# A change to a kernel

A Trainium2 kernel in Tile. Each change is traced through the code before it is run; then its result is given, and at the end why.

## The kernel

This version passes the check below. Parts that the changes do not touch are left out, as marked.

~~~python
from contextlib import ExitStack
import concourse.bass as bass
import concourse.tile as tile
from concourse import mybir
from concourse._compat import with_exitstack
from concourse.masks import make_identity
F32 = mybir.dt.float32
BF16 = mybir.dt.bfloat16
F16 = mybir.dt.float16
I32 = mybir.dt.int32
AF = mybir.ActivationFunctionType
OP = mybir.AluOpType
AX = mybir.AxisListType
P = 128
ALPHA = 0.2
EPS = 1e-5
TILES = 34
GT = 5
PITCH = 36
CHUNK = 18
RUN = 84
KC = 4
def bcast(ap, parts=P):
    return bass.AP(tensor=ap.tensor, offset=ap.offset, ap=[[0, parts], *[list(x) for x in ap.ap]])
@with_exitstack
def kernel_body(ctx: ExitStack, tc: tile.TileContext, x, src, dst, w_heads, b_heads, a_heads,
# ... lines 27 to 29 left out
    N, F = x.shape
    E = src.shape[0]
    H, D = b_heads.shape
    HD = H * D
    R1 = HD + H
    R2 = F + 1
    NE = w1.shape[0]
    KF = F // P
    KH = HD // P
    NB = -(-N // P)
    LAST = N - (NB - 1) * P
    EP = P - 1
    W = CHUNK * KC
    SEGS = -(-E // (EP * W))
    EC = SEGS * W
    FULL = E // EC
    REST = E - FULL * EC
    LO = 2 * W
    PG = 7
    assert P - 16 < FULL < EP and LO < REST and W * PG <= 512
    CAP = TILES * P
    PIT = PITCH * P
    SLOTS = NB * PIT
    assert 2 * NB <= P and RUN <= (PITCH - TILES - 1) * P
    CB = 7
    assert NB % CB == 0 and NB % PG == 0
    tiles = [TILES] * NB
    mean_tiles = (E - N) * LAST // N + LAST
    tiles[NB - 1] = min(TILES, -(-(mean_tiles + 256) // (P * GT)) * GT)
    RBL = 3
    NCH = -(-NB // RBL)
    ZROW = NB * P
    dram = ctx.enter_context(tc.tile_pool(name="dram", bufs=1, space=bass.MemoryType.DRAM))
    srt = dram.tile([2 * SLOTS + E + RUN, 1], F16, name="srt")
    srow = dram.tile([NB * PIT], BF16, name="srow")
    tab1 = dram.tile([NB * P + 1, R1], F32, name="tab1")
    ssrc1 = dram.tile([NB * P, H], F32, name="ssrc1")
    ssrc2 = dram.tile([NB * P, 1], F32, name="ssrc2")
    tab2 = dram.tile([NB * P + 1, R2], F32, name="tab2")
    const = ctx.enter_context(tc.tile_pool(name="const", bufs=1))
    banks = {}
    def psum_of(stage, es, **bufs):
        assert sum(bufs.values()) <= 8
        banks["pool"] = es.enter_context(tc.tile_pool(name=f"psum_{stage}", bufs=1, space=bass.MemoryType.PSUM))
        banks["bufs"] = bufs
    def bank(tag, name):
        return banks["pool"].tile([P, 512], F32, tag=tag, name=name, bufs=banks["bufs"][tag])
    ident = const.tile([P, P], F32, name="ident")
    make_identity(nc, ident)
    iota_n = const.tile([P, P], F32, name="iota_n")
    nc.gpsimd.iota(iota_n, pattern=[[1, P]], base=0, channel_multiplier=0, allow_small_or_imprecise_dtypes=True)
    iota_p = const.tile([P, 1], F32, name="iota_p")
    nc.gpsimd.iota(iota_p, pattern=[[0, 1]], base=0, channel_multiplier=1, allow_small_or_imprecise_dtypes=True)
    iota_e = const.tile([P, NE], F32, name="iota_e")
    nc.gpsimd.iota(iota_e, pattern=[[1, NE]], base=0, channel_multiplier=0, allow_small_or_imprecise_dtypes=True)
    zero = const.tile([1, R1], F32, name="zero")
    nc.vector.memset(zero, 0.0)
    nc.sync.dma_start(tab1[ZROW:, :], zero)
    nc.sync.dma_start(tab2[ZROW:, :], zero[:, :R2])
    dst_idx = [const.tile([P, RBL * PITCH], I32, name=f"dst_idx{c}") for c in range(NCH)]
    sloc = [const.tile([P, RBL * PITCH], F32, name=f"sloc{c}") for c in range(NCH)]
    over_i = const.tile([1, 1], I32, name="over_i")
    good = const.tile([P, 1], F32, name="good")
    far = const.tile([P, 2], I32, name="far")
    far_block = const.tile([P, 1], F32, name="far_block")
    far_good = const.tile([P, 1], F32, name="far_good")
    far_dst = const.tile([P, 1], I32, name="far_dst")
    far_src = const.tile([P, 1], I32, name="far_src")
    far_at = const.tile([P, NB], F32, name="far_at")
    s1 = const.tile([P, NB, H], F32, name="s1")
    s2 = const.tile([P, NB, 1], F32, name="s2")
    sel1 = const.tile([P, NB, 3, H], BF16, name="sel1")
    sel2 = const.tile([P, NB, 3, 1], BF16, name="sel2")
    def pieces(pool, to, of, k):
        left = pool.tile([P, NB, k], F32, name=f"left{k}")
        nc.vector.tensor_copy(to[:, :, 0, :], of)
        nc.vector.tensor_sub(left, of, to[:, :, 0, :])
        nc.vector.tensor_copy(to[:, :, 1, :], left)
        nc.vector.tensor_sub(left, left, to[:, :, 1, :])
        nc.vector.tensor_copy(to[:, :, 2, :], left)
    mid = ctx.enter_context(tc.tile_pool(name="mid_c", bufs=1))
    C2 = F + 2
    sort = ExitStack()
    psum_of("sort", sort, up=1, pos=1, run=1, pt=1, ph=2, pk=2)
    sp = sort.enter_context(tc.tile_pool(name="sort", bufs=1))
    sw = sort.enter_context(tc.tile_pool(name="sort_w", bufs=2))
    src_i = sp.tile([EP, EC], I32, name="src_i")
    dst_i = sp.tile([EP, EC], I32, name="dst_i")
    dig = sp.tile([EP, EC], F16, name="dig")
    kept = sp.tile([EP, 2, EC], F16, name="kept")
    tmp = sp.tile([EP, EC], I32, name="tmp")
    def load_edges(engine, to, of, lo, hi):
        rows = of[:FULL * EC].rearrange("(p c) -> p c", c=EC)
        for r0, r1 in ((0, P - 16), (P - 16, FULL)):
            engine.dma_start(to[r0:r1, lo:hi], rows[r0:r1, lo:hi])
        hi = min(hi, REST)
        engine.dma_start(to[FULL:FULL + 1, lo:hi], of[FULL * EC + lo:FULL * EC + hi].rearrange("(p c) -> p c", p=1))
    def blocks_of(lo, hi):
        nc.vector.tensor_single_scalar(tmp[:, lo:hi], src_i[:, lo:hi], 7, op=OP.logical_shift_right)
        if lo == 0:
            nc.vector.tensor_copy(dig[:, lo:hi], tmp[:, lo:hi])
        else:
            nc.scalar.copy(dig[:, lo:hi], tmp[:, lo:hi])
    def numbers_kept():
        nc.vector.tensor_scalar(src_i, src_i, P - 1, 3, op0=OP.bitwise_and, op1=OP.logical_shift_left)
        nc.vector.tensor_single_scalar(tmp, dst_i, 10, op=OP.logical_shift_right)
        nc.vector.scalar_tensor_tensor(kept[:, 0, :], src_i, 8.0, tmp, op0=OP.add, op1=OP.add)
        nc.vector.tensor_single_scalar(dst_i, dst_i, 1023, op=OP.bitwise_and)
        nc.scalar.copy(kept[:, 1, :], dst_i)
    block_no = sp.tile([EP, NB, KC], F16, name="block_no")
    place_no = sp.tile([EP, RUN, KC], F16, name="place_no")
    before = sp.tile([P, P], F16, name="before")
    eye = sp.tile([P, P], F16, name="eye")
    ones = sp.tile([P, P], F32, name="ones")
    none = sp.tile([P, NB * PITCH // 3], F16, name="none")
    B2 = 2 * NB
    whats = [sp.tile([EP, CHUNK * B2 + P - B2, KC], F16, name=f"what{i}") for i in range(2)]
    start = sp.tile([P, 1], F32, name="start")
    count = sp.tile([P, SEGS * KC], F16, name="count")
    end = sp.tile([P, 1 + SEGS * KC], F32, name="end")
    left = sp.tile([EP, EC], F16, name="left")
    seg = [{} for _ in range(SEGS)]
    def by_column(of, g):
        return of[:, g * W:(g + 1) * W].rearrange("p (j k) -> p j k", k=KC)
    def over(of, n):
        return of[:, :, None, :].to_broadcast([EP, CHUNK, n, KC])
    def each(of, n):
        return of[:, None, :, :].to_broadcast([EP, CHUNK, n, KC])
    def lefts(g0, g1):
        cols = slice(g0 * W, g1 * W)
        digs = dig[:, cols].rearrange("p (s j k) -> p s j k", j=CHUNK, k=KC)
        to = left[:, cols].rearrange("p (s j k) -> p s j k", j=CHUNK, k=KC)
        nc.vector.memset(left[:, cols], 0.0)
        for d in range(1, CHUNK):
            same = sw.tile([EP, 7, CHUNK - 1, KC], F16, name="same")[:, :g1 - g0, d - 1:, :]
            nc.vector.tensor_tensor(same, digs[:, :, d:, :], digs[:, :, :CHUNK - d, :], op=OP.is_equal)
            nc.vector.tensor_add(to[:, :, d:, :], to[:, :, d:, :], same)
    def rows_of_blocks(g):
        here = seg[g]["here"] = sw.tile([EP, CHUNK, NB, KC], F16, name="here", bufs=4)
        nc.vector.tensor_tensor(here, over(by_column(dig, g), NB), each(block_no, NB), op=OP.is_equal)
    def counts_before(g):
        here = seg[g]["here"]
        up_ps = bank("up", "up_ps")
        for j in range(CHUNK):
            nc.tensor.matmul(up_ps[:, :NB * KC], before[:EP, :], here[:, j].rearrange("p b k -> p (b k)"),
                             start=(j == 0), stop=(j == CHUNK - 1))
        up = seg[g]["up"] = sw.tile([P, NB, KC], F16, name="up", bufs=3)
        nc.scalar.copy(up.rearrange("p b k -> p (b k)"), up_ps[:, :NB * KC])
        for i in range(2):
            nc.sync.dma_start(count[i * NB:(i + 1) * NB, g * KC:(g + 1) * KC], up[EP:, :, :])
    def places_before(g):
        mine = seg[g]["mine"] = sw.tile([EP, CHUNK, NB, KC], F16, name="mine", bufs=2)
        nc.vector.tensor_mul(mine, seg[g]["here"], each(seg[g]["up"][:EP], NB))
    def places(g):
        mine = seg[g]["mine"]
        pos = seg[g]["pos"] = bank("pos", "pos")
        for b in range(0, NB, PG):
            nc.tensor.matmul(pos[:, :W * PG], eye[:EP, :], mine[:, :, b:b + PG, :], start=(b == 0), stop=(b == NB - PG))
    def both_sides(g):
        place = sw.tile([EP, W], F16, name="place")
        sums = sw.tile([EP, W], F32, name="sums")
# ... lines 191 to 194 left out
        slot = seg[g]["slot"] = sw.tile([EP, CHUNK, RUN, KC], F16, name="slot")
# ... lines 196 to 203 left out
        to = seg[g]["to"] = sw.tile([P, KC], I32, name="to", bufs=4)
        nc.vector.tensor_copy(to[:B2], end[:B2, c0:c0 + KC])
    def append(g):
        run_ps = bank("run", "run_ps")
        for k in range(KC):
            for j in range(CHUNK):
                nc.tensor.matmul(run_ps[:, k * RUN:(k + 1) * RUN], whats[g % 2][:, j * B2:j * B2 + P, k], seg[g]["slot"][:, j, :, k],
                                 start=(j == 0), stop=(j == CHUNK - 1))
        run = sw.tile([P, KC, RUN], F16, name="run", bufs=3)
        nc.scalar.copy(run[:B2].rearrange("p k r -> p (k r)"), run_ps[:B2, :KC * RUN])
        for k in range(KC):
            nc.gpsimd.indirect_dma_start(
                out=srt, out_offset=bass.IndirectOffsetOnAxis(ap=seg[g]["to"][:B2, k:k + 1], axis=0),
                in_=run[:B2, k, :], in_offset=None)
        seg[g] = None
    C1 = HD + 2 * H
    wt = sp.tile([P, KF, C1], F32, name="wt")
    bias = sp.tile([P, C1], F32, name="bias")
    BR = 65
    bias_b = sp.tile([P, C1], BF16, name="bias_b")
    bias3 = sp.tile([BR, C1], BF16, name="bias3")
    three = sp.tile([BR, P], BF16, name="three")
    a_s = [sp.tile([P, H, D], F32, name=f"a_{i}") for i in range(2)]
    chunks = {}
    blocks = {}
    def feature_weights():
        pr = sp.tile([P, H, D], F32, name="pr")
# ... lines 231 to 241 left out
    def load_x(c):
        xc = sw.tile([P, CB, F], F32, name="xc", bufs=2)
        c0 = c * CB
        full = min(CB, N // P - c0)
        if full < CB:
            nc.vector.memset(xc[:, full, :], 0.0)
            nc.sync.dma_start(xc[:LAST, full, :], x[(NB - 1) * P:, :])
        nc.sync.dma_start(xc[:, :full, :], x[c0 * P:(c0 + full) * P, :].rearrange("(b p) f -> p b f", p=P))
        chunks[c] = {"x": xc}
    def spread(c):
        st = sw.tile([P, CB, nc.vector.BN_STATS_DIM], F32, name="st")
        mv = chunks[c]["mv"] = sw.tile([P, CB, 2], F32, name="mv")
        for i in range(CB):
            nc.vector.bn_stats(st[:, i, :], chunks[c]["x"][:, i, :])
            nc.vector.bn_aggr(mv[:, i, :], st[:, i, :])
        rstd = chunks[c]["rstd"] = sw.tile([P, CB], F32, name="rstd")
        nc.vector.tensor_scalar_add(rstd, mv[:, :, 1], EPS)
        nc.scalar.activation(rstd, rstd, AF.Sqrt)
    def scales(c):
        rstd = chunks[c]["rstd"]
        nc.vector.reciprocal(rstd, rstd)
        shift = chunks[c]["shift"] = sw.tile([P, CB], F32, name="shift")
        nc.vector.scalar_tensor_tensor(shift, chunks[c]["mv"][:, :, 0], -1.0, rstd, op0=OP.mult, op1=OP.mult)
    def normed_x(b):
        c, i = chunks[b // CB], b % CB
        xn = blocks[b] = sw.tile([P, F], F32, name="xn", bufs=2)
        nc.scalar.activation(xn, c["x"][:, i, :], AF.Identity, scale=c["rstd"][:, i:i + 1], bias=c["shift"][:, i:i + 1])
    def turned_x(b):
        pt = bank("pt", "pt")
        for k in range(KF):
            nc.tensor.transpose(pt[:, k * P:(k + 1) * P], blocks[b][:, k * P:(k + 1) * P], ident)
        blocks[b] = pt
    def turned_copy(b):
        xt = sw.tile([P, KF, P], F32, name="xt", bufs=3)
        nc.scalar.copy(xt.rearrange("p k n -> p (k n)"), blocks[b][:, :F])
        blocks[b] = xt
    def products(b):
        ph = bank("ph", "ph")
        pk = bank("pk", "pk")
        for to, cols in ((ph, slice(0, HD)), (pk[:, :2 * H], slice(HD, C1))):
            for k in range(KF):
                nc.tensor.matmul(to, blocks[b][:, k, :], wt[:, k, cols], start=(k == 0), stop=False)
            nc.tensor.matmul(to, three, bias3[:, cols], start=False, stop=True)
        blocks[b] = ph, pk
    def table_rows(b):
        ph, pk = blocks.pop(b)
        row = sw.tile([P, C1], F32, name="row", bufs=2)
        nc.scalar.copy(row[:, HD:], pk[:, :2 * H])
        nc.scalar.copy(row[:, :HD], ph)
        nc.scalar.copy(s1[:, b, :], row[:, R1:])
        nc.sync.dma_start(tab1[b * P:(b + 1) * P, :], row[:, :R1])
    def tick(n):
        for stage, behind in ((table_rows, 4), (products, 3), (turned_copy, 2), (turned_x, 1), (normed_x, 0)):
            if 0 <= n - behind < NB:
                stage(n - behind)
        if (n + 3) % CB == 0 and n + 3 < NB:
            spread((n + 3) // CB)
        if (n + 1) % CB == 0 and n + 1 < NB:
            scales((n + 1) // CB)
            if (n + 1) // CB + 1 < NB // CB:
                load_x((n + 1) // CB + 1)
    gam = mid.tile([P, KH], F32, name="gam")
    bet = mid.tile([P, KH], F32, name="bet")
    wo = mid.tile([P, KH, C2], F32, name="wo")
    bo = mid.tile([P, C2], F32, name="bo")
    ao = sp.tile([P, 2, F], F32, name="ao")
    ones_m = sp.tile([P, P], F32, name="ones_m")
    def load_middle():
        with nc.allow_non_contiguous_dma(reason="a column of 128 features"):
            nc.sync.dma_start(gam, g_heads.rearrange("h d -> (h d)").rearrange("(k p) -> p k", p=P))
            nc.sync.dma_start(bet, beta_heads.rearrange("h d -> (h d)").rearrange("(k p) -> p k", p=P))
        nc.sync.dma_start(wo[:, :, :F], w_out.rearrange("(k p) n -> p k n", p=P))
        nc.sync.dma_start(bo[:, :F], bcast(b_out))
        nc.sync.dma_start(ao, bcast(a_out.rearrange("(s f) -> s f", s=2)))
    def middle_weights():
        pr = sp.tile([P, H, D], F32, name="pr").rearrange("p h d -> p (h d)")[:, :F]
        for i in range(2):
            for of in [wo[:, k, :] for k in range(KH)] + [bo]:
                nc.vector.scalar_tensor_tensor(pr, of[:, :F], 1.0, ao[:, 1 - i, :], op0=OP.mult, op1=OP.mult,
                                               accum_out=of[:, F + i:F + i + 1])
        pw = bank("ph", "pw")
        for k in range(KH):
            nc.tensor.matmul(pw[:, :C2], ones_m, wo[:, k, :], start=(k == 0), stop=(k == KH - 1))
        nc.vector.tensor_sub(bo, bo, pw[:, :C2])
    with tc.manual_schedule():
# ... lines 327 to 337 left out
        nc.gpsimd.iota(block_no, pattern=[[1, NB], [0, KC]], base=0, channel_multiplier=0,
                       allow_small_or_imprecise_dtypes=True)
        nc.gpsimd.iota(place_no, pattern=[[1, RUN], [0, KC]], base=0, channel_multiplier=0,
                       allow_small_or_imprecise_dtypes=True)
# ... lines 342 to 348 left out
        nc.vector.tensor_scalar(before, iota_n, iota_p, None, op0=OP.is_gt)
# ... lines 350 to 356 left out
        nc.vector.tensor_single_scalar(start, iota_p, float(NB), op=OP.is_ge)
        nc.vector.tensor_scalar_mul(start, start, float(SLOTS - NB * PIT))
        nc.vector.scalar_tensor_tensor(start, iota_p, float(PIT), start, op0=OP.mult, op1=OP.add)
        nc.vector.tensor_copy(end[:, :1], start)
        blocks_of(0, LO)
        stages = [(places_before, 2), (rows_of_blocks, 4), (append, 0), (counts_before, 3), (places, 2), (both_sides, 1)]
        FIRST = -4
# ... lines 364 to 379 left out
        most = sp.tile([P, 3], F32, name="most")
        cap = sp.tile([P, 1], F32, name="cap")
# ... lines 382 to 386 left out
        sums = sp.tile([P, 2, NB], F32, name="sums")
# ... lines 388 to 391 left out
        first = sp.tile([P, NB], F32, name="first")
# ... lines 393 to 395 left out
        own = sp.tile([P, NB], F32, name="own_far")
        nc.vector.tensor_scalar(own, up_to[:, NB:2 * NB], iota_p, None, op0=OP.is_gt)
        nc.vector.scalar_tensor_tensor(own, up_to[:, :NB], iota_p, own, op0=OP.is_le, op1=OP.mult)
        nc.vector.tensor_reduce(far_good, own, axis=AX.X, op=OP.add)
        at = sp.tile([P, 2], F32, name="at")
        picked = sp.tile([P, 2, NB], F32, name="picked")
        nc.vector.tensor_mul(picked[:, 0, :], own, first)
        nc.vector.tensor_mul(picked[:, 1, :], own, iota_n[:, :NB])
        nc.vector.tensor_reduce(at, picked, axis=AX.X, op=OP.add)
# ... lines 405 to 424 left out
    def read_back(pool, c):
        n = min(RBL, NB - c * RBL) * PITCH
        t0 = c * RBL * PIT
        got = pool.tile([P, 2, P], F16, name="got", bufs=2)
        for i in range(2):
            nc.sync.dma_start(got[:n, i, :], srt[i * SLOTS + t0:i * SLOTS + t0 + n * P, :].rearrange(
                "(t p) k -> t (p k)", p=P))
        yield
        num = pool.tile([P, P], I32, name="num")
        nc.vector.tensor_scalar_mul(num[:n], got[:n, 0, :], good[:n])
        own = pool.tile([P, P], I32, name="own")
        nc.vector.tensor_single_scalar(own[:n], num[:n], 3, op=OP.logical_shift_right)
        lf = pool.tile([P, P], F32, name="lf")
        nc.vector.tensor_scalar_add(lf[:n], own[:n], -1.0)
        nc.vector.tensor_single_scalar(num[:n], num[:n], 7, op=OP.bitwise_and)
        df = pool.tile([P, P], F32, name="df")
        nc.vector.scalar_tensor_tensor(df[:n], num[:n], 1024.0, got[:n, 1, :], op0=OP.mult, op1=OP.add)
        void = pool.tile([P, P], F32, name="void")
        nc.vector.tensor_single_scalar(void[:n], lf[:n], 0.0, op=OP.is_lt)
        nc.vector.scalar_tensor_tensor(df[:n], void[:n], float(2 * ZROW), df[:n], op0=OP.mult, op1=OP.add)
        nc.vector.tensor_scalar_min(df[:n], df[:n], float(ZROW))
        lb = pool.tile([P, P], BF16, name="lb", bufs=2)
        nc.vector.tensor_copy(lb[:n], lf[:n])
        pe = bank("mid", "pe")
        nc.tensor.transpose(pe[:, :n], df[:n, :], ident[:n, :n])
        nc.tensor.transpose(pe[:, P:P + n], lf[:n, :], ident[:n, :n])
        yield
        nc.sync.dma_start(srow[t0:t0 + n * P].rearrange("(t p) -> t p", p=P), lb[:n])
        nc.vector.tensor_copy(dst_idx[c][:, :n], pe[:, :n])
        nc.vector.tensor_copy(sloc[c][:, :n], pe[:, P:P + n])
    def read_far(pool):
        got = pool.tile([P, 2, 32], F16, name="got_far")
# ... lines 457 to 461 left out
        num = pool.tile([P, 2], I32, name="num_far")
# ... lines 463 to 465 left out
        f = pool.tile([P, 3], F32, name="f_far")
# ... lines 467 to 477 left out
    def edge_weights(pool, ee, sc):
        lr = pool.tile(list(sc.shape), F32, name="lr", bufs=2)
        nc.vector.scalar_tensor_tensor(lr, sc, ALPHA, sc, op0=OP.mult, op1=OP.max)
        nc.scalar.activation(ee, lr, AF.Exp, scale=-1.0)
    def edges(es, layer, table, sel, ssrc, k, width, block_done, more=None):
        row = width + k
        GB = 6 if k > 1 else 8
        RB = 6
        eb = es.enter_context(tc.tile_pool(name=f"edge_b{layer}", bufs=1))
        if k > 1:
            iota_ps = bank("iota", "iota_ps")
            nc.vector.tensor_copy(iota_ps[:, :P], iota_n)
        groups = [(b, g) for b in range(NB) for g in range(-(-tiles[b] // GT))]
        now = [{} for _ in groups]
        accs = {}
        def tile_of(n, name, shape, bufs, dtype=F32):
            now[n][name] = eb.tile(shape, dtype, name=name, bufs=bufs)
            return now[n][name]
        def where(n):
            b, g = groups[n]
            return b, b // RBL, (b % RBL) * PITCH + g * GT
        def size(n):
            b, g = groups[n]
            return min(GT, tiles[b] - g * GT)
        far_gt = eb.tile([P, row], F32, name="far_gt")
        far_ee = eb.tile([P, k], F32, name="far_ee")
        def far_messages():
# ... lines 505 to 507 left out
            ss = eb.tile([P, k], F32, name="far_ss")
# ... lines 509 to 516 left out
            nc.vector.tensor_add(ss, ss, far_gt[:, width:])
            edge_weights(eb, far_ee, ss)
            yield
            if k > 1:
                hv = far_gt[:, :width].rearrange("p (h d) -> p h d", h=k)
                nc.vector.tensor_mul(hv, hv, far_ee[:, :, None].to_broadcast([P, k, width // k]))
        def sources(n):
            b, g = groups[n]
            r0 = b * PIT + g * GT * P
            rb = tile_of(n, "rb", [P, GT * P], RB, BF16)
            nc.sync.dma_start(rb[:, :size(n) * P], bcast(srow[r0:r0 + size(n) * P]))
        def gather(n):
            b, c, t0 = where(n)
            gt = tile_of(n, "gt", [P, GT, row], GB)
            for j in range(size(n)):
                nc.gpsimd.indirect_dma_start(
                    out=gt[:, j, :], out_offset=None, in_=table,
                    in_offset=bass.IndirectOffsetOnAxis(ap=dst_idx[c][:, t0 + j:t0 + j + 1], axis=0))
        def one_hot(n):
            ot = tile_of(n, "ot", [P, GT * P], 3, BF16)
            cols = size(n) * P
            nc.vector.tensor_scalar(ot[:, :cols], now[n]["rb"][:, :cols], iota_p, None, op0=OP.is_equal)
        def source_sums(n):
            ot = now[n]["ot"]
            ps = now[n]["ps"] = bank("ps", "ps")
            for j in range(size(n)):
                nc.tensor.matmul(ps[:, j * 3 * k:(j + 1) * 3 * k], ot[:, j * P:(j + 1) * P],
                                 sel[:, groups[n][0]].rearrange("p t k -> p (t k)"), start=True, stop=True)
        def weigh(n):
            nt = size(n)
            ssum = eb.tile([P, GT, k], F32, name="ssum", bufs=2)[:, :nt]
            nc.vector.tensor_reduce(ssum, now[n]["ps"][:, :nt * 3 * k].rearrange("p (j t k) -> p j k t", j=nt, t=3),
                                    axis=AX.X, op=OP.add)
            nc.vector.tensor_add(ssum, ssum, now[n]["gt"][:, :nt, width:])
            if k > 1:
                ee = now[n]["ee"] = bank("ee", "ee")[:, :nt * k].rearrange("p (j k) -> p j k", j=nt)
            else:
                ee = tile_of(n, "ee", [P, GT, k], 3)[:, :nt]
            edge_weights(eb, ee, ssum)
        def messages(n):
            b, c, t0 = where(n)
            nt = size(n)
            gt, ee = now[n]["gt"][:, :nt], now[n]["ee"]
            hot = tile_of(n, "hot", [P, GT, P], 3)[:, :nt]
            sl = sloc[c][:, t0:t0 + nt]
            if k > 1:
                nc.vector.tensor_tensor(hot, iota_ps[:, None, :P].to_broadcast([P, nt, P]),
                                        sl[:, :, None].to_broadcast([P, nt, P]), op=OP.is_equal)
                msg = tile_of(n, "msg", [P, GT, width], 3)[:, :nt]
                nc.vector.tensor_mul(msg.rearrange("p j (h d) -> p j h d", h=k),
                                     gt[:, :, :width].rearrange("p j (h d) -> p j h d", h=k),
                                     ee[:, :, :, None].to_broadcast([P, nt, k, width // k]))
            else:
                now[n]["msg"] = gt
                for j in range(nt):
                    nc.vector.tensor_scalar(hot[:, j, :], iota_n, sl[:, j:j + 1], ee[:, j, :],
                                            op0=OP.is_equal, op1=OP.mult)
            if n + 1 == len(groups) or groups[n + 1][0] > b:
                far_hot = tile_of(n, "far_hot", [P, P], 2)
                nc.vector.tensor_scalar(far_hot, iota_n, far_at[:, b:b + 1], None if k > 1 else far_ee,
                                        op0=OP.is_equal, **({} if k > 1 else {"op1": OP.mult}))
        def add(n):
            b, g = groups[n]
            if g == 0:
                accs[b] = bank("acc", "acc")
            for j in range(size(n)):
                nc.tensor.matmul(accs[b][:, :width], now[n]["hot"][:, j, :], now[n]["msg"][:, j, :width],
                                 start=(g == 0 and j == 0), stop=False)
            last = "far_hot" in now[n]
            if last:
                nc.tensor.matmul(accs[b][:, :width], now[n]["far_hot"], far_gt[:, :width], start=False, stop=True)
            now[n] = None
            return b if last else None
        stages = [(weigh, 2), (messages, 1), (source_sums, 4), (add, 0), (one_hot, 5), (sources, 5 + RB), (gather, GB)]
        running = []
        t = -5 - RB
        with tc.manual_schedule():
            if layer == 1:
                for _ in read_back(eb, 0):
                    pass
                running.append((t, read_back(eb, 1)))
            running.append((-5, far_messages()))
            while t < len(groups) or running or (more and more(len(groups))):
                if layer == 1 and 0 <= t < len(groups) and t % (RBL * -(-TILES // GT)) == 0:
                    c = groups[t][0] // RBL + 2
                    if c < NCH:
                        running.append((t, read_back(eb, c)))
                for stage, ahead in stages:
                    if 0 <= t + ahead < len(groups):
                        b = stage(t + ahead)
                        if b is not None:
                            running.append((t + 2, block_done(b, accs.pop(b)[:, :width])))
                for of in list(running):
                    if of[0] <= t and next(of[1], True):
                        running.remove(of)
                if more and t < len(groups):
                    more()
                t += 1
    def every_edge(es, layer, table, ssrc, k, width):
        row = width + k
        rows = NB * P
        EP = 125
        EC = E // EP
        assert EP * EC == E
        gd = es.enter_context(tc.tile_pool(name=f"any_d{layer}", bufs=1, space=bass.MemoryType.DRAM))
        gc = es.enter_context(tc.tile_pool(name=f"any_c{layer}", bufs=1))
        gw = es.enter_context(tc.tile_pool(name=f"any_w{layer}", bufs=1))
        sums = gd.tile([rows + P, width], F32, name=f"sums{layer}")
        zeros = gc.tile([P, width], F32, name="zeros")
        nc.vector.memset(zeros, 0.0)
        for b in range(NB + 1):
            nc.sync.dma_start(sums[b * P:(b + 1) * P, :], zeros)
        lower = gc.tile([P, P], F32, name="lower")
        nc.vector.tensor_scalar(lower, iota_n, iota_p, None, op0=OP.is_lt)
        with tc.For_i(0, EC, 1) as i:
            si = gw.tile([EP, 1], I32, name="si")
            nc.sync.dma_start(si, src.rearrange("(p c) -> p c", p=EP)[:, bass.ds(i, 1)])
            di = gw.tile([EP, 1], I32, name="di")
            nc.sync.dma_start(di, dst.rearrange("(p c) -> p c", p=EP)[:, bass.ds(i, 1)])
            gt = gw.tile([EP, row], F32, name="gt_any")
            nc.gpsimd.indirect_dma_start(out=gt, out_offset=None, in_=table,
                                         in_offset=bass.IndirectOffsetOnAxis(ap=di, axis=0))
            sg = gw.tile([EP, k], F32, name="sg")
            nc.gpsimd.indirect_dma_start(out=sg, out_offset=None, in_=ssrc,
                                         in_offset=bass.IndirectOffsetOnAxis(ap=si, axis=0))
            nc.vector.tensor_add(sg, sg, gt[:, width:])
            ee = gw.tile([EP, k], F32, name="ee_any")
            edge_weights(gw, ee, sg)
            hv = gt[:, :width].rearrange("p (h d) -> p h d", h=k)
            nc.vector.tensor_mul(hv, hv, ee[:, :, None].to_broadcast([EP, k, width // k]))
            sf = gw.tile([EP, 1], F32, name="sf")
            nc.vector.tensor_copy(sf, si)
            wide = gw.tile([EP, P], F32, name="wide")
            nc.vector.tensor_copy(wide, sf.to_broadcast([EP, P]))
            pt = bank("pt", "pt_any")
            nc.tensor.transpose(pt[:, :EP], wide, ident[:EP, :EP])
            same = gw.tile([EP, EP], F32, name="same")
            nc.vector.tensor_scalar(same, pt[:EP, :EP], sf, None, op0=OP.is_equal)
            prev = gw.tile([EP, EP], F32, name="prev")
            nc.vector.tensor_mul(prev, same, lower[:EP, :EP])
            many = gw.tile([EP, 1], F32, name="many")
            nc.vector.tensor_reduce(many, prev, axis=AX.X, op=OP.max)
            to = gw.tile([EP, 1], F32, name="to")
            nc.vector.tensor_scalar(to, iota_p[:EP], float(rows), sf, op0=OP.add, op1=OP.subtract)
            nc.vector.scalar_tensor_tensor(to, to, many, sf, op0=OP.mult, op1=OP.add)
            ti = gw.tile([EP, 1], I32, name="ti")
            nc.vector.tensor_copy(ti, to)
            acc = bank("acc", "acc_any")
            nc.tensor.matmul(acc[:EP, :width], same, gt[:, :width], start=True, stop=True)
            old = gw.tile([EP, width], F32, name="old")
            nc.gpsimd.indirect_dma_start(out=old, out_offset=None, in_=sums,
                                         in_offset=bass.IndirectOffsetOnAxis(ap=ti, axis=0))
            nc.vector.tensor_add(old, old, acc[:EP, :width])
            nc.gpsimd.indirect_dma_start(out=sums, out_offset=bass.IndirectOffsetOnAxis(ap=ti, axis=0),
                                         in_=old, in_offset=None)
        return sums
    def middle(ms):
        mw = ms.enter_context(tc.tile_pool(name="mid_w", bufs=2))
        def block_done(b, acc):
            av = acc.rearrange("p (h d) -> p h d", h=H)
            mean = mw.tile([P, H], F32, name="mean")
            nc.vector.tensor_reduce(mean, av, axis=AX.X, op=OP.add)
            nc.vector.tensor_scalar_mul(mean, mean, 1.0 / D)
            hc = mw.tile([P, H, D], F32, name="hc")
            nc.vector.tensor_sub(hc, av, mean[:, :, None].to_broadcast([P, H, D]))
            sq = mw.tile([P, H, D], F32, name="sq")
            nc.scalar.activation(sq, hc, AF.Square)
            yield
            rs = mw.tile([P, H], F32, name="rs")
            nc.vector.tensor_reduce(rs, sq, axis=AX.X, op=OP.add)
            nc.vector.tensor_scalar(rs, rs, 1.0 / D, EPS, op0=OP.mult, op1=OP.add)
            nc.scalar.activation(rs, rs, AF.Sqrt)
            yield
            nc.vector.reciprocal(rs, rs)
            nc.vector.tensor_mul(hc, hc, rs[:, :, None].to_broadcast([P, H, D]))
            hf = hc.rearrange("p h d -> p (h d)")
            pt = bank("mid", "pt2")
            for k in range(KH):
                nc.tensor.transpose(pt[:, k * P:(k + 1) * P], hf[:, k * P:(k + 1) * P], ident)
            yield
            yield
            ht = mw.tile([P, KH, P], F32, name="ht")
            ex = mw.tile([P, KH, P], F32, name="ex")
            for k in range(KH):
                nc.scalar.activation(ht[:, k, :], pt[:, k * P:(k + 1) * P], AF.Relu, scale=gam[:, k:k + 1],
                                     bias=bet[:, k:k + 1])
                nc.scalar.activation(ex[:, k, :], pt[:, k * P:(k + 1) * P], AF.Exp, scale=gam[:, k:k + 1],
                                     bias=bet[:, k:k + 1])
            yield
            nc.vector.scalar_tensor_tensor(ht, ex, 1.0, ht, op0=OP.min, op1=OP.add)
            ph = bank("mid", "ph2")
            for k in range(KH):
                nc.tensor.matmul(ph[:, :C2], ht[:, k, :], wo[:, k, :], start=(k == 0), stop=(k == KH - 1))
            yield
            yield
            row = mw.tile([P, C2], F32, name="row2")
            nc.vector.tensor_add(row, ph[:, :C2], bo)
            nc.sync.dma_start(tab2[b * P:(b + 1) * P, :], row[:, :R2])
            with nc.allow_non_contiguous_dma(reason="one element of a node"):
                nc.sync.dma_start(ssrc2[b * P:(b + 1) * P, :], row[:, R2:])
            nc.vector.tensor_copy(s2[:, b, :], row[:, R2:])
        return block_done
    def tail(ts):
        BB = 4
        tp = ts.enter_context(tc.tile_pool(name="tok_c", bufs=1))
        tw = ts.enter_context(tc.tile_pool(name="tok_w", bufs=2))
        gam2 = tp.tile([P, F], F32, name="gam2")
        nc.scalar.dma_start(gam2, bcast(g_out))
        bet2 = tp.tile([P, F], F32, name="bet2")
        nc.scalar.dma_start(bet2, bcast(beta_out))
        rws = tp.tile([P, KF, NE], F32, name="rws")
        nc.scalar.dma_start(rws, router.rearrange("(k p) e -> p k e", p=P))
        w1s = tp.tile([P, NE, KF, F], F32, name="w1s")
        nc.scalar.dma_start(w1s, w1.rearrange("e (k p) n -> p e k n", p=P))
        b1s = tp.tile([P, NE, KF], F32, name="b1s")
        nc.scalar.dma_start(b1s, b1)
        b2s = tp.tile([NE, F], F32, name="b2s")
        nc.scalar.dma_start(b2s, b2)
        w2s = tp.tile([P, NE, KF, F], F32, name="w2s")
        for e in range(NE):
            nc.scalar.dma_start(w2s[:, e], w2[e].rearrange("(k p) n -> p k n", p=P))
        def load_x(c0):
            xq = tw.tile([P, BB, F], F32, name="xq", bufs=4)
            nb = min(BB, NB - c0)
            full = min(nb, N // P - c0)
            if full < nb:
                nc.vector.memset(xq[:, full, :], 0.0)
                nc.sync.dma_start(xq[:LAST, full, :], x[(NB - 1) * P:, :])
            if full:
                nc.sync.dma_start(xq[:, :full, :], x[c0 * P:(c0 + full) * P, :].rearrange("(b p) f -> p b f", p=P))
            return xq
        def scale_of(of):
            s6 = tw.tile([P, nc.vector.BN_STATS_DIM], F32, name="s6")
            m2 = tw.tile([P, 2], F32, name="m2")
            nc.vector.bn_stats(s6, of)
            nc.vector.bn_aggr(m2, s6)
            r = tw.tile([P, 1], F32, name="r")
            nc.vector.tensor_scalar_add(r, m2[:, 1:], EPS)
            nc.scalar.activation(r, r, AF.Sqrt)
            return m2, r
        def normed(to, of, m2, r):
            nc.vector.reciprocal(r, r)
            nc.vector.tensor_scalar(to, of, m2[:, 0:1], r, op0=OP.subtract, op1=OP.mult)
        state = {"next": load_x(0), "credit": 0.0}
        todo = []
        def block_done(b, acc):
            i = b % BB
            c0 = b - i
            nb = min(BB, NB - c0)
            if i == 0:
                while len(todo) > 1:
                    more(1)
                state["x"] = state["next"]
                if c0 + BB < NB:
                    state["next"] = load_x(c0 + BB)
                state["tokt"] = tw.tile([P, KF, BB * P], F32, name="tokt", bufs=3)
                state["logits"] = tw.tile([P, BB, NE], F32, name="logits", bufs=3)
            xq, tokt, logits = state["x"], state["tokt"], state["logits"]
            xc = xq[:, i, :]
            m2, r = scale_of(acc)
            yield
            hb = tw.tile([P, F], F32, name="hb")
            normed(hb, acc, m2, r)
            nc.vector.tensor_mul(hb, hb, gam2)
            nc.vector.tensor_add(hb, hb, bet2)
            ex = tw.tile([P, F], F32, name="ex2")
            nc.scalar.activation(ex, hb, AF.Exp)
            yield
            nc.vector.tensor_scalar(ex, ex, 1.0, -1.0, op0=OP.min, op1=OP.add)
            nc.vector.scalar_tensor_tensor(ex, hb, 0.0, ex, op0=OP.max, op1=OP.add)
            nc.vector.tensor_add(xc, xc, ex)
            m2, r = scale_of(xc)
            yield
            tok = tw.tile([P, F], F32, name="tok")
            normed(tok, xc, m2, r)
            nc.vector.tensor_add(xc, xc, tok)
            pt = bank("pt", "pt3")
            for k in range(KF):
                nc.tensor.transpose(pt[:, k * P:(k + 1) * P], tok[:, k * P:(k + 1) * P], ident)
            yield
            yield
            nc.scalar.copy(tokt[:, :, i * P:(i + 1) * P], pt[:, :F].rearrange("p (k n) -> p k n", k=KF))
            yield
            pl = bank("pt", "pl")
            for k in range(KF):
                nc.tensor.matmul(pl[:, :NE], tokt[:, k, i * P:(i + 1) * P], rws[:, k, :],
                                 start=(k == 0), stop=(k == KF - 1))
            yield
            yield
            nc.vector.tensor_copy(logits[:, i, :], pl[:, :NE])
            if i == nb - 1:
                comb = tw.tile([P, BB, NE], F32, name="comb", bufs=3)
                yield from routes(logits[:, :nb, :], nb, comb[:, :nb])
                todo.append(experts(c0, nb, xq, tokt, comb))
        def routes(logits, nb, comb):
            def over_experts(v):
                return v[:, :, None].to_broadcast([P, nb, NE])
            def scratch(name, *dims):
                return tw.tile([P, BB, *dims], F32, name=name)[:, :nb]
# ... lines 816 to 849 left out
        def experts(c0, nb, xq, tokt, comb):
            W = nb * P
            pairs = [(i, min(i + 2, nb)) for i in range(0, nb, 2)]
            ct = tw.tile([NE, BB * P], F32, name="ct")
            def combine():
                pc = bank("ffn", "pc")
                for i in range(nb):
                    nc.tensor.transpose(pc[:NE, i * P:(i + 1) * P], comb[:, i, :], ident)
                return lambda: nc.vector.tensor_copy(ct[:, :W], pc[:NE, :W])
            def biases(lo, hi):
                pb2 = bank("ffn", "pb2")
                for i in range(lo, hi):
                    nc.tensor.matmul(pb2[:, (i - lo) * F:(i - lo + 1) * F], ct[:, i * P:(i + 1) * P], b2s,
                                     start=True, stop=True)
                return lambda: nc.vector.tensor_add(
                    xq[:, lo:hi, :], xq[:, lo:hi, :], pb2[:, :(hi - lo) * F].rearrange("p (i f) -> p i f", f=F))
            def inner(e, f, h1):
                ph = bank("ffn", "ph3")
                for k in range(KF):
                    nc.tensor.matmul(ph[:, :W], w1s[:, e, k, f * P:(f + 1) * P], tokt[:, k, :W],
                                     start=(k == 0), stop=(k == KF - 1))
                return lambda: nc.scalar.activation(h1[:, f, :W], ph[:, :W], AF.Gelu, bias=b1s[:, e, f:f + 1])
            def outer(e, lo, hi, h1):
                py = bank("ffn", "py")
                for i in range(lo, hi):
                    for k in range(KF):
                        nc.tensor.matmul(py[:, (i - lo) * F:(i - lo + 1) * F], h1[:, k, i * P:(i + 1) * P],
                                         w2s[:, e, k, :], start=(k == 0), stop=(k == KF - 1))
                def take():
                    for i in range(lo, hi):
                        nc.vector.scalar_tensor_tensor(xq[:, i, :], py[:, (i - lo) * F:(i - lo + 1) * F],
                                                       comb[:, i, e:e + 1], xq[:, i, :], op0=OP.mult, op1=OP.add)
                return take
            def all_steps():
                yield combine()
                h1s = {}
                for e in range(NE + 1):
                    if e < NE:
                        h1s[e] = tw.tile([P, KF, BB * P], F32, name="h1")
                        for f in range(KF):
                            yield inner(e, f, h1s[e])
                    for lo, hi in pairs:
                        if e == 0:
                            yield biases(lo, hi)
                        else:
                            yield outer(e - 1, lo, hi, h1s[e - 1])
            behind = []
            todo_steps = all_steps()
            while True:
                if len(behind) > 1:
                    behind.pop(0)()
                take = next(todo_steps, None)
                if take is None:
                    break
                behind.append(take)
                yield True
            for take in behind:
                take()
                yield True
# ... lines 909 to 911 left out
            if nb:
                nc.sync.dma_start(out[c0 * P:(c0 + nb) * P, :].rearrange("(b p) f -> p b f", p=P), xq[:, :nb, :])
        def more(steps=None):
            if steps is None:
                state["credit"] = min(state["credit"] + 1.5, 2.0)
                steps = int(state["credit"])
                state["credit"] -= steps
            some = bool(todo)
            while todo and steps:
                if next(todo[0], None):
                    steps -= 1
                else:
                    todo.pop(0)
            return some
        return block_done, more
    with ExitStack() as es:
        psum_of("first", es, acc=2, ps=2, ee=2, mid=1, iota=1)
        edges(es, 1, tab1, sel1, ssrc1, H, HD, middle(es))
        pieces(es.enter_context(tc.tile_pool(name="sel2", bufs=1)), sel2, s2, 1)
    with ExitStack() as es:
        psum_of("second", es, acc=2, ps=2, ffn=3, pt=1)
        done, more = tail(es)
        edges(es, 2, tab2, sel2, ssrc2, 1, F, done, more)
    with tc.If(nc.values_load(over_i[:1, :1], min_val=0, max_val=1) > 0):
        with ExitStack() as es:
            psum_of("first_any", es, acc=2, pt=2, mid=1)
            sums = every_edge(es, 1, tab1, ssrc1, H, HD)
            done = middle(es)
            bw = es.enter_context(tc.tile_pool(name="back", bufs=2))
            for b in range(NB):
                got = bw.tile([P, HD], F32, name="got")
                nc.sync.dma_start(got, sums[b * P:(b + 1) * P, :])
                for _ in done(b, got):
                    pass
        with ExitStack() as es:
            psum_of("second_any", es, acc=1, pt=2, ffn=3)
            sums = every_edge(es, 2, tab2, ssrc2, 1, F)
            done, more = tail(es)
            bw = es.enter_context(tc.tile_pool(name="back2", bufs=2))
            for b in range(NB):
                got = bw.tile([P, F], F32, name="got2")
                nc.sync.dma_start(got, sums[b * P:(b + 1) * P, :])
                for _ in done(b, got):
                    pass
                more(NE * 64)
def kernel(**inputs):
# ... lines 958 to 961 left out
    H, D, F = a["L0_gnn_W_heads"].shape
    NE = a["L0_ffn_b1"].shape[0]
# ... lines 964 to 985 left out
    for name, v in laid.items():
        v = np.ascontiguousarray(v)
        arrays[f"in_{name}_dram"] = v
        args.append(nc.dram_tensor(f"in_{name}_dram", v.shape, mybir.dt.from_np(v.dtype), kind="ExternalInput").ap())
    args.append(nc.dram_tensor("out_dram", a["x"].shape, F32, kind="ExternalOutput").ap())
# ... lines 991 to 995 left out
~~~

## The check

Each version is built for the chip and then run in the instruction-level simulator with its race detector on. The run must end, and the outputs must be finite and agree with the reference within bounds. A version can fail by a data race, a semaphore race, a deadlock, NaN or inf, wrong values, a read of memory that it has not written, or a refusal by the build. The simulator fills memory that was never written with NaN and refuses most reads of bytes that still belong to an earlier tile. Tile gives a tile its slot at its first write; tiles of one tag take their slots in the order in which the code first writes them, while other ready work may be reordered; a deadlock over slots is found when the kernel is built. The race detector takes semaphore waits and drains, with what follows from them, as order. Queue order serves between TensorE's matmuls and transposes, except in the row-tile case below; on another engine it does not order a compute instruction's write after an earlier compute instruction's read, whatever the distance. It also counts as data races, when nothing orders them, two engines on one PSUM bank and 32-partition quadrant, reads included; two matmuls from different row tiles of one tiling mode into one bank and quadrant; and two Pool instructions in which different Q7 cores both read or both write the same 16 partitions, the cores being counted from each operand's start partition. A wait on an engine's compute instruction covers its earlier compute instructions. Most reads of SBUF or PSUM bytes last written under another tensor's name are refused, padding included.

## Change 1, to the kernel above

~~~diff
--- before.py
+++ after.py
@@ -8,6 +8,7 @@
 BF16 = mybir.dt.bfloat16
 F16 = mybir.dt.float16
 I32 = mybir.dt.int32
+U8 = mybir.dt.uint8
 AF = mybir.ActivationFunctionType
 OP = mybir.AluOpType
 AX = mybir.AxisListType
@@ -61,7 +62,7 @@
     ZROW = NB * P
     dram = ctx.enter_context(tc.tile_pool(name="dram", bufs=1, space=bass.MemoryType.DRAM))
     srt = dram.tile([2 * SLOTS + E + RUN, 1], F16, name="srt")
-    srow = dram.tile([NB * PIT], BF16, name="srow")
+    srow = dram.tile([NB * PIT], U8, name="srow")
     tab1 = dram.tile([NB * P + 1, R1], F32, name="tab1")
     ssrc1 = dram.tile([NB * P, H], F32, name="ssrc1")
     ssrc2 = dram.tile([NB * P, 1], F32, name="ssrc2")
@@ -80,6 +81,8 @@
     nc.gpsimd.iota(iota_n, pattern=[[1, P]], base=0, channel_multiplier=0, allow_small_or_imprecise_dtypes=True)
     iota_p = const.tile([P, 1], F32, name="iota_p")
     nc.gpsimd.iota(iota_p, pattern=[[0, 1]], base=0, channel_multiplier=1, allow_small_or_imprecise_dtypes=True)
+    iota_p1 = const.tile([P, 1], F32, name="iota_p1")
+    nc.gpsimd.iota(iota_p1, pattern=[[0, 1]], base=1, channel_multiplier=1, allow_small_or_imprecise_dtypes=True)
     iota_e = const.tile([P, NE], F32, name="iota_e")
     nc.gpsimd.iota(iota_e, pattern=[[1, NE]], base=0, channel_multiplier=0, allow_small_or_imprecise_dtypes=True)
     zero = const.tile([1, R1], F32, name="zero")
@@ -97,9 +100,7 @@
     far_src = const.tile([P, 1], I32, name="far_src")
     far_at = const.tile([P, NB], F32, name="far_at")
     s1 = const.tile([P, NB, H], F32, name="s1")
-    s2 = const.tile([P, NB, 1], F32, name="s2")
     sel1 = const.tile([P, NB, 3, H], BF16, name="sel1")
-    sel2 = const.tile([P, NB, 3, 1], BF16, name="sel2")
     def pieces(pool, to, of, k):
         left = pool.tile([P, NB, k], F32, name=f"left{k}")
         nc.vector.tensor_copy(to[:, :, 0, :], of)
@@ -443,8 +444,8 @@
         nc.vector.tensor_single_scalar(void[:n], lf[:n], 0.0, op=OP.is_lt)
         nc.vector.scalar_tensor_tensor(df[:n], void[:n], float(2 * ZROW), df[:n], op0=OP.mult, op1=OP.add)
         nc.vector.tensor_scalar_min(df[:n], df[:n], float(ZROW))
-        lb = pool.tile([P, P], BF16, name="lb", bufs=2)
-        nc.vector.tensor_copy(lb[:n], lf[:n])
+        lb = pool.tile([P, P], U8, name="lb", bufs=2)
+        nc.vector.tensor_copy(lb[:n], own[:n])
         pe = bank("mid", "pe")
         nc.tensor.transpose(pe[:, :n], df[:n, :], ident[:n, :n])
         nc.tensor.transpose(pe[:, P:P + n], lf[:n, :], ident[:n, :n])
@@ -484,9 +485,8 @@
         GB = 6 if k > 1 else 8
         RB = 6
         eb = es.enter_context(tc.tile_pool(name=f"edge_b{layer}", bufs=1))
-        if k > 1:
-            iota_ps = bank("iota", "iota_ps")
-            nc.vector.tensor_copy(iota_ps[:, :P], iota_n)
+        iota_ps = bank("iota", "iota_ps")
+        nc.vector.tensor_copy(iota_ps[:, :P], iota_n)
         groups = [(b, g) for b in range(NB) for g in range(-(-tiles[b] // GT))]
         now = [{} for _ in groups]
         accs = {}
@@ -520,10 +520,16 @@
             if k > 1:
                 hv = far_gt[:, :width].rearrange("p (h d) -> p h d", h=k)
                 nc.vector.tensor_mul(hv, hv, far_ee[:, :, None].to_broadcast([P, k, width // k]))
+        scores = {}
+        def block_scores(n):
+            b = groups[n][0]
+            if b not in scores:
+                scores[b] = eb.tile([P, P], F32, name="scores", bufs=3)
+                nc.sync.dma_start(scores[b], bcast(ssrc[b * P:(b + 1) * P, :].rearrange("n k -> (n k)")))
         def sources(n):
             b, g = groups[n]
             r0 = b * PIT + g * GT * P
-            rb = tile_of(n, "rb", [P, GT * P], RB, BF16)
+            rb = tile_of(n, "rb", [P, GT * P], RB, U8)
             nc.sync.dma_start(rb[:, :size(n) * P], bcast(srow[r0:r0 + size(n) * P]))
         def gather(n):
             b, c, t0 = where(n)
@@ -535,18 +541,31 @@
         def one_hot(n):
             ot = tile_of(n, "ot", [P, GT * P], 3, BF16)
             cols = size(n) * P
-            nc.vector.tensor_scalar(ot[:, :cols], now[n]["rb"][:, :cols], iota_p, None, op0=OP.is_equal)
+            nc.vector.tensor_scalar(ot[:, :cols], now[n]["rb"][:, :cols], iota_p1, None, op0=OP.is_equal)
         def source_sums(n):
             ot = now[n]["ot"]
             ps = now[n]["ps"] = bank("ps", "ps")
             for j in range(size(n)):
                 nc.tensor.matmul(ps[:, j * 3 * k:(j + 1) * 3 * k], ot[:, j * P:(j + 1) * P],
                                  sel[:, groups[n][0]].rearrange("p t k -> p (t k)"), start=True, stop=True)
+        def hots(n):
+            b, c, t0 = where(n)
+            nt = size(n)
+            hot = tile_of(n, "hot", [P, GT, P], 3 if k > 1 else 6)[:, :nt]
+            nc.vector.tensor_tensor(hot, iota_ps[:, None, :P].to_broadcast([P, nt, P]),
+                                    sloc[c][:, t0:t0 + nt, None].to_broadcast([P, nt, P]), op=OP.is_equal)
+            return hot
         def weigh(n):
             nt = size(n)
             ssum = eb.tile([P, GT, k], F32, name="ssum", bufs=2)[:, :nt]
-            nc.vector.tensor_reduce(ssum, now[n]["ps"][:, :nt * 3 * k].rearrange("p (j t k) -> p j k t", j=nt, t=3),
-                                    axis=AX.X, op=OP.add)
+            if k > 1:
+                nc.vector.tensor_reduce(ssum, now[n]["ps"][:, :nt * 3 * k].rearrange("p (j t k) -> p j k t", j=nt, t=3),
+                                        axis=AX.X, op=OP.add)
+            else:
+                left = eb.tile([P, P], F32, name="left_out", bufs=2)
+                for j in range(nt):
+                    nc.vector.scalar_tensor_tensor(left, now[n]["hot"][:, j, :], 1.0, scores[groups[n][0]],
+                                                   op0=OP.mult, op1=OP.mult, accum_out=ssum[:, j, :])
             nc.vector.tensor_add(ssum, ssum, now[n]["gt"][:, :nt, width:])
             if k > 1:
                 ee = now[n]["ee"] = bank("ee", "ee")[:, :nt * k].rearrange("p (j k) -> p j k", j=nt)
@@ -557,20 +576,16 @@
             b, c, t0 = where(n)
             nt = size(n)
             gt, ee = now[n]["gt"][:, :nt], now[n]["ee"]
-            hot = tile_of(n, "hot", [P, GT, P], 3)[:, :nt]
-            sl = sloc[c][:, t0:t0 + nt]
             if k > 1:
-                nc.vector.tensor_tensor(hot, iota_ps[:, None, :P].to_broadcast([P, nt, P]),
-                                        sl[:, :, None].to_broadcast([P, nt, P]), op=OP.is_equal)
+                hots(n)
                 msg = tile_of(n, "msg", [P, GT, width], 3)[:, :nt]
                 nc.vector.tensor_mul(msg.rearrange("p j (h d) -> p j h d", h=k),
                                      gt[:, :, :width].rearrange("p j (h d) -> p j h d", h=k),
                                      ee[:, :, :, None].to_broadcast([P, nt, k, width // k]))
             else:
                 now[n]["msg"] = gt
-                for j in range(nt):
-                    nc.vector.tensor_scalar(hot[:, j, :], iota_n, sl[:, j:j + 1], ee[:, j, :],
-                                            op0=OP.is_equal, op1=OP.mult)
+                hot = now[n]["hot"][:, :nt]
+                nc.vector.tensor_mul(hot, hot, ee[:, :nt].to_broadcast([P, nt, P]))
             if n + 1 == len(groups) or groups[n + 1][0] > b:
                 far_hot = tile_of(n, "far_hot", [P, P], 2)
                 nc.vector.tensor_scalar(far_hot, iota_n, far_at[:, b:b + 1], None if k > 1 else far_ee,
@@ -588,8 +603,10 @@
             now[n] = None
             return b if last else None
         stages = [(weigh, 2), (messages, 1), (source_sums, 4), (add, 0), (one_hot, 5), (sources, 5 + RB), (gather, GB)]
+        if k == 1:
+            stages = [(weigh, 2), (messages, 1), (add, 0), (hots, 3), (block_scores, 12), (gather, GB)]
         running = []
-        t = -5 - RB
+        t = -5 - RB if k > 1 else -12
         with tc.manual_schedule():
             if layer == 1:
                 for _ in read_back(eb, 0):
@@ -604,7 +621,7 @@
                 for stage, ahead in stages:
                     if 0 <= t + ahead < len(groups):
                         b = stage(t + ahead)
-                        if b is not None:
+                        if stage == add and b is not None:
                             running.append((t + 2, block_done(b, accs.pop(b)[:, :width])))
                 for of in list(running):
                     if of[0] <= t and next(of[1], True):
@@ -714,7 +731,6 @@
             nc.sync.dma_start(tab2[b * P:(b + 1) * P, :], row[:, :R2])
             with nc.allow_non_contiguous_dma(reason="one element of a node"):
                 nc.sync.dma_start(ssrc2[b * P:(b + 1) * P, :], row[:, R2:])
-            nc.vector.tensor_copy(s2[:, b, :], row[:, R2:])
         return block_done
     def tail(ts):
         BB = 4
@@ -896,7 +912,7 @@
             behind = []
             todo_steps = all_steps()
             while True:
-                if len(behind) > 1:
+                if len(behind) > 2:
                     behind.pop(0)()
                 take = next(todo_steps, None)
                 if take is None:
@@ -927,11 +943,10 @@
     with ExitStack() as es:
         psum_of("first", es, acc=2, ps=2, ee=2, mid=1, iota=1)
         edges(es, 1, tab1, sel1, ssrc1, H, HD, middle(es))
-        pieces(es.enter_context(tc.tile_pool(name="sel2", bufs=1)), sel2, s2, 1)
     with ExitStack() as es:
-        psum_of("second", es, acc=2, ps=2, ffn=3, pt=1)
+        psum_of("second", es, acc=2, iota=1, ffn=4, pt=1)
         done, more = tail(es)
-        edges(es, 2, tab2, sel2, ssrc2, 1, F, done, more)
+        edges(es, 2, tab2, None, ssrc2, 1, F, done, more)
     with tc.If(nc.values_load(over_i[:1, :1], min_val=0, max_val=1) > 0):
         with ExitStack() as es:
             psum_of("first_any", es, acc=2, pt=2, mid=1)
@@ -944,7 +959,7 @@
                 for _ in done(b, got):
                     pass
         with ExitStack() as es:
-            psum_of("second_any", es, acc=1, pt=2, ffn=3)
+            psum_of("second_any", es, acc=1, pt=2, ffn=4)
             sums = every_edge(es, 2, tab2, ssrc2, 1, F)
             done, more = tail(es)
             bw = es.enter_context(tc.tile_pool(name="back2", bufs=2))
~~~

### Trace

1. The diff, in order.
   - `U8` is defined and `srow` becomes U8.
   - `iota_p1` (p+1) is added.
   - `s2` and `sel2` go.
   - `read_back` writes `lb` as U8 from `own`.
   - `iota_ps` is made in both layers.
   - `block_scores` adds tag `scores`, bufs 3, read from `ssrc`.
   - `rb` becomes U8, and `one_hot` compares with `iota_p1`.
   - `hots` is split out, with tag `hot` at 6 bufs in layer 2.
   - `weigh` gains a dot product with `accum_out` and tag `left_out`.
   - `messages` scales `hot` in place.
   - Layer 2 gets its own stage list and a start of t = -12.
   - The append to `running` requires `stage == add`.
   - The `s2` copy and the `pieces` call for `sel2` go.
   - `len(behind) > 2` replaces `> 1`.
   - Bank counts become `acc=2, iota=1, ffn=4, pt=1` and `acc=1, pt=2, ffn=4`.

2. Does `own` fit in U8? `kept[:, 0]` is 8·local + 8 + (dst>>10), so `own` = num>>3 runs from 0 (void) to 128. The row held local or -1; it now holds local+1 or 0. `one_hot` compares with p+1, from 1 to 128, so void matches nothing and local l matches partition l. The Trainium skill's VectorE page says operands are converted to fp32, with integers exact below 2^24, so a U8 stream against an fp32 `[P, 1]` scalar compares exactly. `srow`, `lb` and `rb` are all U8, so the Sync-queue DMAs do not cast. `ot` stays BF16 for the matmul against `sel1`.

3. PSUM totals. "second" is 2+1+4+1 = 8 and "second_any" is 1+2+4 = 7, both within `assert sum(bufs.values()) <= 8`. Layer 2 no longer asks for tag `ps`, since `source_sums` is out of its list; `ee` for k == 1 is in SBUF. `iota_ps` is written by VectorE before any `hots` and read only by VectorE. `hots` takes one PSUM input (`iota_ps`) and one SBUF input (`sloc`), so the limit of one PSUM tensor input holds.

4. Who writes the bytes that `scores` reads? `middle`'s `nc.sync.dma_start(ssrc2[b * P:(b + 1) * P, :], row[:, R2:])` writes all 128 rows of every block, the last included. With k = 1, `rearrange("n k -> (n k)")` gives 128 contiguous floats, and `bcast` gives [[0,128],[1,128]], matching the `[P, P]` tile. `ssrc2` is a Tile DRAM tile, and `srow` is read back through the same `bcast` form after its own DMA writes, so the dependency is traced by tile. The source is fully written.

5. Layer 2 stages, first trips. At t = -12 `block_scores(0)` loads block 0. `gather(0)` comes at t = -8, `hots(0)` at -3, `weigh(0)` at -2, `messages(0)` at -1, `add(0)` at 0. Every reader follows its writer in code order.
   A middle block, with 34 tiles in 7 groups: `scores[b]` is first written at t = 7b-12, and its third predecessor is last read by `weigh(7(b-3)+6)` at t = 7b-17. Three slots suffice and the slot wait points backwards.
   `hot(n)` lives from t = n-3 to n, four of 6 slots. `gt(n)` at t = n-8 takes the slot of group n-8, whose `add` is emitted earlier in the same trip.
   The seventh group has nt = 4: `hots` writes 4 slices, and `weigh`, `messages` and `add` read only j < 4.

6. Does `hots` returning a tile start a bogus generator? `if stage == add and b is not None` lets only `add` through. In layer 1 the other stages return None as before; `messages` calls `hots` itself with 3 bufs, and nothing still names the removed `sl`.

7. The dot product. `hot[:, j, :]` is 0 or 1 with at most one 1, `scores` is finite, and `accum_out=ssum[:, j, :]` is `[P, 1]`; `middle_weights` uses the same form onto columns not written before, so the output is overwritten. The sum is the single score, or 0 for a void slot. The in-place `tensor_mul` follows `weigh(n)` by one trip on VectorE; Tile traces the overlap on `hot` and puts in the waits. `now[n]["ee"]` is the full `[P, GT, 1]` tile, so `ee[:, :nt]` broadcasts along its unit dim. Void slots gather the zero row and have `hot` = 0. The values match the old formula, without the bf16 pieces.

8. Does the longer `behind` break a read? Before step k, takes up to k-3 have been emitted, against k-2 earlier. With KF = 2 and two pairs: combine 0, inner 1 and 2, biases 3 and 4. Biases at step 3 read `ct`, whose take 0 is emitted just then.
   First outer: inner(1,·) at 5 and 6, outer(0) at 7, takes to 4 emitted; `h1` needs take 2.
   Final trip: inner(NE-1,0) at x, inner(NE-1,1) at x+1, outer(NE-2) at x+2 and x+3, outer(NE-1) at x+4, with takes to x+1 emitted: exactly enough.

9. That margin is thin, so the sizes matter. With one pair, outer(NE-1) would sit at x+3, with takes only to x: the second half of `h1` would be read unwritten. With KF = 1, biases would sit at step 2, before take 0.
   On KF: `py` holds two blocks of F in 512 columns, so F is at most 256, and the grouping by pairs suggests F = 256, KF = 2.
   On nb: NB is a multiple of 7 with 2·NB <= 128, and E a multiple of 125. N = 8000 and E = 256000 fit every assert: SEGS = 28, EC = 2016, FULL = 126, REST = 1984, NB = 63. Then the last chunk has nb = 63 mod 4 = 3, giving pairs (0,2) and (2,3): two pairs, the safe case. The shapes are not printed outright; NB of 14, 21, 42 or 49 would fail.

10. Banks under `behind`: three takes at most are outstanding and `ffn` has 4 banks; bank n-4's take is already emitted when step n writes. `h1`, 2 bufs: the outers of e-2 are emitted in trip e-1, before `h1` of e is first written. Leftover takes are drained before the output DMA. No cycle forms, in the fallback path either.

11. SBUF in layer 2: +7680 (`hot`), +1536 (`scores`), +1024 (`left_out`); -7680 (`rb`), -3840 (`ot`), and `s2` and `sel2` go. The sum shrinks. Lines left out in `edges`, `experts` and `far_messages` were not examined.

12. Weighing. The riskiest new access is the last expert's `outer` read of `h1` under the deeper `behind`; `for lo, hi in pairs`, with two pairs in every chunk, closes it by a margin of zero, on shapes inferred from the asserts. The U8 row, the scores and the slot counts all close. The forecast is a pass, with a read of unwritten `h1` as the remaining risk.

Verdict before the run: it passes the check (chance of passing: 85 in 100).

### Result

The version read memory that it had not written, or went out of bounds.

~~~text
RuntimeError: Attempt to read data for sbuf tensor h1_38597 (id: 6342) accessed memory that's potentially conflicting with
  - h1_38571 (line 904, id: 6340)
~~~

## Trying a fix

Step 9 found it: `h1_38597` is the last expert's `h1` in a chunk with one pair, read by `outer` before its second Gelu, over bytes of `h1_38571`. A repair must emit that take earlier; bounding `behind` by `len(pairs)` keeps the deeper lag for chunks with two pairs.

~~~diff
--- before.py
+++ after.py
@@ -913,5 +913,5 @@
             todo_steps = all_steps()
             while True:
-                if len(behind) > 2:
+                if len(behind) > min(2, len(pairs)):
                     behind.pop(0)()
                 take = next(todo_steps, None)
~~~

With one pair, takes through step k-2 are emitted before step k, so the last `outer` at x+3 follows the Gelu of x+1. Two-pair chunks keep their lag and exact margin. Fewer outstanding takes need no more `ffn` banks, and no tile is added. The fallback uses the same loop. A race or wrong value that the early stop hid is the remaining risk; a pass is likely. Chance of passing: 90 in 100.

The patched version passed the check.

The pass bears out the fault in chunks with one pair, since only those chunks differ between the two versions; there the margin was not thin but short by one take. The pass does not name KF, the expert or the shapes, and the patched version was not run on a chip. The patch cures the fault and gives up the deeper lag only in those chunks. "A repair must emit that take earlier" is too strict: holding the last `outer` back one step would also do.

## Why change 1 failed

The deciding rule is emission order: Tile ties a read only to writes emitted before it, and the printed loop sets that order. Before the change, `if len(behind) > 1:` had emitted takes to k-2 before step k, enough even for one pair. A chip would be harmed (not run): no write of that half of the new `h1` comes before the read for a semaphore to wait on, so the matmul would take leftover activations and give wrong output.

The trace in hindsight. Step 9 had the failure in hand: "With one pair, outer(NE-1) would sit at x+3, with takes only to x". It then chose N = 8000 and E = 256000 because they fit the asserts, and step 12 hardened this into "two pairs in every chunk". The asserts do not select that case: N = 6250 and E = 200000 give NB = 49, SEGS = 22, EC = 1584, FULL = 126 and REST = 416, and fit as well.

The printed code hinted the other way. In `tail`'s `load_x`, `if full:` guards `full = min(nb, N // P - c0)` being 0, which happens when the last chunk holds only the partial block: NB mod 4 = 1, one pair. The real shapes are not printed, but a margin of zero resting on chosen ones was no closing line.

The slot, bank and byte counts of steps 3, 5, 10 and 11 hold.

To carry over. When a change defers the emission of writes, count writer against reader for every chunk length that the code allows, the shortest last chunk included. Shapes that merely fit the asserts do not rule that chunk out.
